# A change to a kernel

A Trainium2 kernel in raw Bass. Each change is traced through the code before it is run; then its result is given, and at the end why.

## The inputs

From the reference program:

~~~python
kernel_name = 'mk_seq_postln_d1_jaxref_r4_386a6e'
_drawn_inputs = setup_inputs
def setup_inputs(seed: int=0):
    np.random.seed(seed)
    _w = jnp.asarray
    def _L0_attn_setup():
        import jax, jax.numpy as jnp
        import numpy as np
        B, N, D = (2, 1024, 512)
        H, DH, W = (8, 128, 128)
        SCALE = 8.0
        def _l2norm(t):
            return t / jnp.maximum(jnp.linalg.norm(t, axis=-1, keepdims=True), 1e-12)
        key = jax.random.key(seed)
        ks = jax.random.split(key, 5)
        return {'x': jax.random.normal(ks[0], (B, N, D), jnp.float32), 'Wq': jax.random.normal(ks[1], (H * DH, D), jnp.float32) * 0.02, 'Wkv': jax.random.normal(ks[2], (2 * H * DH, D), jnp.float32) * 0.02, 'q_scale': jnp.ones((DH,), jnp.float32), 'k_scale': jnp.ones((DH,), jnp.float32), 'Wg': jax.random.normal(ks[3], (H, D), jnp.float32) * 0.02, 'bg': jnp.zeros((H,), jnp.float32), 'Wo': jax.random.normal(ks[4], (D, H * DH), jnp.float32) * 0.02}
    _L0_attn_in = _L0_attn_setup()
    def _L0_ffn_setup():
        import jax, jax.numpy as jnp
        import numpy as np
        B, S, DIM = (2, 512, 512)
        INTER = 256
        E = 8
        K = 2
        N_SHARED = 1
        ROUTE_SCALE = 1.0
        key = jax.random.key(seed)
        ks = jax.random.split(key, 8)
        s_in = 1.0 / np.sqrt(DIM)
        s_hid = 1.0 / np.sqrt(INTER)
        return {'x': jax.random.normal(ks[0], (B, S, DIM), dtype=jnp.float32), 'gate_w': jax.random.normal(ks[1], (E, DIM), dtype=jnp.float32) * s_in, 'w1': jax.random.normal(ks[2], (E, INTER, DIM), dtype=jnp.float32) * s_in, 'w2': jax.random.normal(ks[3], (E, DIM, INTER), dtype=jnp.float32) * s_hid, 'w3': jax.random.normal(ks[4], (E, INTER, DIM), dtype=jnp.float32) * s_in, 'ws1': jax.random.normal(ks[5], (N_SHARED * INTER, DIM), dtype=jnp.float32) * s_in, 'ws2': jax.random.normal(ks[6], (DIM, N_SHARED * INTER), dtype=jnp.float32) * s_hid, 'ws3': jax.random.normal(ks[7], (N_SHARED * INTER, DIM), dtype=jnp.float32) * s_in}
    _L0_ffn_in = _L0_ffn_setup()
    _d = {'L0_attn_x': _L0_attn_in['x'], 'L0_attn_Wq': _L0_attn_in['Wq'], 'L0_attn_Wkv': _L0_attn_in['Wkv'], 'L0_attn_q_scale': _L0_attn_in['q_scale'], 'L0_attn_k_scale': _L0_attn_in['k_scale'], 'L0_attn_Wg': _L0_attn_in['Wg'], 'L0_attn_bg': _L0_attn_in['bg'], 'L0_attn_Wo': _L0_attn_in['Wo'], 'L0_ffn_gate_w': _L0_ffn_in['gate_w'], 'L0_ffn_w1': _L0_ffn_in['w1'], 'L0_ffn_w2': _L0_ffn_in['w2'], 'L0_ffn_w3': _L0_ffn_in['w3'], 'L0_ffn_ws1': _L0_ffn_in['ws1'], 'L0_ffn_ws2': _L0_ffn_in['ws2'], 'L0_ffn_ws3': _L0_ffn_in['ws3']}
    _x0 = _d['L0_attn_x']
    _d['L0_attn_x'] = jax.random.normal(jax.random.fold_in(jax.random.key(seed), 1), (4, 1024, 512), dtype=_x0.dtype)
    del _x0
    return _d
def setup_inputs(seed=0):
    import zlib
    import numpy as np
    out = dict(_drawn_inputs(seed))
    spreads = {'L0_attn_q_scale': (1.0, 0.6), 'L0_attn_k_scale': (1.0, 0.6), 'L0_attn_bg': (0.0, 0.8)}
    factors = {'L0_attn_Wq': 2.705, 'L0_attn_Wg': 5.837}
    for name, (base, spread) in spreads.items():
        noise = np.random.default_rng([zlib.crc32(name.encode()), seed]).standard_normal(out[name].shape)
        drawn = base * np.exp(spread * noise) if base else spread * noise
        out[name] = jnp.asarray(drawn.astype(out[name].dtype))
    for name, factor in factors.items():
        out[name] = (out[name] * factor).astype(out[name].dtype)
    return out
~~~

## The kernel

This version passes the check below. Parts that the changes do not touch are left out, as marked.

~~~python
from contextlib import ExitStack
import concourse.bass as bass
from concourse import mybir
ALU = mybir.AluOpType
ACT = mybir.ActivationFunctionType
F32 = mybir.dt.float32
F32R = mybir.dt.float32r
U32 = mybir.dt.uint32
I32 = mybir.dt.int32
AX_X = mybir.AxisListType.X
P = 128
D = 512
DC = D // P
H = 8
T = 4096
NT = T // P
BLOCKS = 8
E = 8
I = 256
IC = I // P
EPS = 1e-5
BIG = 1e38
GRP = 512
HPG = GRP // P
NX = (2 * T + E * (P - 1)) // P
NX += NX % 2
# ... lines 27 to 32 stand in the diff
    slot_d = nc.dram_tensor("slot_d", [NX * P, 2], F32, kind="Internal").ap()
    eo_d = nc.dram_tensor("eo_d", [2 * T + NX * P, D], F32, kind="Internal").ap()
    z_d = nc.dram_tensor("z_d", [T, D], F32, kind="Internal").ap()
    with ExitStack() as ctx:
        def sem(name):
            return ctx.enter_context(nc.semaphore(name))
        def sbuf(stack, name, shape, dt=F32):
            return stack.enter_context(nc.sbuf_tensor(name, shape, dt))
        bank = [ctx.enter_context(nc.psum_tensor(f"bank{i}", [P, GRP], F32)) for i in range(8)]
        psA, psS, psT, psO, psY = bank[0:2], bank[2:4], bank[4:6], bank[6], bank[7]
        ident = sbuf(ctx, "ident", [P, P])
        logits = sbuf(ctx, "logits", [P, NT, 2 * E])
        rstd = sbuf(ctx, "rstd", [P, 1])
        nhalf = sbuf(ctx, "nhalf", [P, HPG])
        bn6 = sbuf(ctx, "bn6", [P, 6])
        mv = sbuf(ctx, "mv", [P, 2])
        vareps = sbuf(ctx, "vareps", [P, 1])
        rec = sbuf(ctx, "rec", [P, NT, 2, 2])
        slot_u = sbuf(ctx, "slot_u", [P, 2, NT], U32)
        idx_u = sbuf(ctx, "idx_u", [P, NX], U32)
        dst_u = sbuf(ctx, "dst_u", [P, NX], U32)
        slot_f = sbuf(ctx, "slot_f", [P, 2, NX])
# ... lines 55 to 69 stand in the diff
        prevm = sbuf(sa, "prevm", [P, P])
        flag = sbuf(sa, "flag", [P, NT // 2])
        mask = sbuf(sa, "mask", [P, 2, 2, P])
        xt = sbuf(sa, "xt", [P, 2, DC, P])
        xh = sbuf(sa, "xh", [P, 2, DC, P], F32R)
        xl = sbuf(sa, "xl", [P, 2, DC, P], F32R)
        xr = sbuf(sa, "xr", [P, 2, D])
        sq = sbuf(sa, "sq", [P, GRP])
        ssum = sbuf(sa, "ssum", [P, HPG])
        ssmax = sbuf(sa, "ssmax", [P, HPG])
        rnorm = sbuf(sa, "rnorm", [P, HPG])
        qkn = sbuf(sa, "qkn", [P, 4, GRP])
        qT = sbuf(sa, "qT", [P, H, P])
        kT = sbuf(sa, "kT", [P, 2, H, P])
        vv = sbuf(sa, "vv", [P, 2, H, P])
        pp = sbuf(sa, "pp", [P, H, 2 * P])
# ... lines 86 to 92 stand in the diff
        gs = sbuf(sa, "gs", [P, H])
        pT = sbuf(sa, "pT", [P, HPG, 2 * P])
        oh = sbuf(sa, "oh", [P, H, P], F32R)
        ol = sbuf(sa, "ol", [P, H, P], F32R)
        x2h = sbuf(sa, "x2h", [P, DC, P], F32R)
        x2l = sbuf(sa, "x2l", [P, DC, P], F32R)
        stage = [pp[:, :, :].rearrange("p h (a c) -> p (h a c)", c=GRP // 2).rearrange("p (c n) -> p c n", n=GRP),
                 kT[:, :, :, :].rearrange("p s h d -> p (s h d)").rearrange("p (c n) -> p c n", n=GRP)]
        stage += [passing[:, i, :, :] for i in range(4)]
        sa.close()
        sb = ExitStack()
        s3 = ExitStack()
# ... lines 105 to 126 left out
        sbuf(s1, "to_the_last_two_experts", [P, ((E - 2) * IC * GRP * 4 - used) // 4])
        fs = sbuf(s1, "fs", [P, DC, GRP])
        s1.close()
        w2e = sbuf(sb, "w2e", [P, E, IC, GRP])
        sh13h = sbuf(sb, "sh13h", [P, DC, GRP], F32R)
        sh13l = sbuf(sb, "sh13l", [P, DC, GRP], F32R)
        sh2 = sbuf(sb, "sh2", [P, IC, GRP])
        bx = sbuf(sb, "bx", [P, 2, D])
        bh = sbuf(sb, "bh", [P, 2, DC, P], F32R)
        bl = sbuf(sb, "bl", [P, 2, DC, P], F32R)
# ... lines 137 to 145 left out
        w13h = sbuf(sb, "w13h", [P, E, DC, GRP], F32R)
        w13l = sbuf(sb, "w13l", [P, E, DC, GRP], F32R)
# ... lines 148 to 153 left out
        w_in = [sem(f"w_in{i}") for i in range(6)]
        w_hi = sem("w_hi")
        w_lo = sem("w_lo")
        wg_split = sem("wg_split")
        qks_s = sem("qks_s")
        xt_in = [sem(f"xt_in{i}") for i in range(2)]
        xr_in = [sem(f"xr_in{i}") for i in range(2)]
        x_hi = sem("x_hi")
        x_lo = sem("x_lo")
        proj = sem("proj")
        sq_s = sem("sq_s")
        ss_s = sem("ss_s")
# ... lines 166 to 172 stand in the diff
        tr_s = sem("tr_s")
        trev = sem("trev")
        sim_s = sem("sim_s")
        mask_s = sem("mask_s")
        masked = sem("masked")
        nmx_s = sem("nmx_s")
        exp_s = sem("exp_s")
        gden_s = sem("gden_s")
        gs_s = sem("gs_s")
        pn_s = sem("pn_s")
        pt_s = sem("pt_s")
        ptev = sem("ptev")
# ... lines 185 to 188 left out
        res_s = sem("res_s")
# ... lines 190 to 233 left out
        wres_s = sem("wres_s")
        eo_out = [sem(f"eo_out{i}") for i in range(2)]
        exo_out = [sem(f"exo_out{i}") for i in range(2)]
        g_in = [sem(f"g_in{i}") for i in range(2)]
        z_in = [sem(f"z_in{i}") for i in range(2)]
        y_s = sem("y_s")
        fbn = sem("fbn")
        fmv = sem("fmv")
        fve = sem("fve")
        frs = sem("frs")
        fnm = sem("fnm")
        o_s = sem("o_s")
# ... lines 246 to 253 stand in the diff
            return 7 * s + PROJ.index(name) + 1
        NW = 8
        def in_steps(eng, step):
            for s in range(4):
                step(s, s % 2)
            with eng.Fori(2, NT // 2) as i:
                step(2 * i, 0, middle=True)
                step(2 * i + 1, 1, middle=True)
            step(NT, 0)
            step(NT + 1, 1)
            step(NT + 2, 0)
        def settled(eng):
# ... lines 266 to 309 left out
        def _(sp):
            sp.dma_start(xt[:, 0, :, :], xT[:, 0:P].rearrange("(c p) n -> p c n", p=P)).then_inc(xt_in[0], 16)
            for n in range(NW):
                if n >= 6:
                    sp.wait_ge(w_lo, n - 5)
                if n < 6:
                    c0 = [0, H * P, GRP, H * P + GRP, 2 * H * P, 2 * H * P + GRP][n]
                    src = wqkvT[:, c0:c0 + GRP].rearrange("(c p) n -> p c n", p=P)
                else:
                    src = woT[(n - 6) * HPG * P:(n - 5) * HPG * P, :].rearrange("(c p) n -> p c n", p=P)
                sp.dma_start(stage[n % 6], src).then_inc(w_in[n % 6], 16)
            def weights(e, n, part):
# ... lines 322 to 324 left out
                c = slice(part * DC // 2, (part + 1) * DC // 2)
# ... lines 326 to 334 left out
            def step(s, par, middle=False):
                proj_on, attn_on, out_on, route_on = stages(s, middle)
                if not middle and s == NT:
                    sp.wait_ge(proj, 7 * NT)
# ... lines 339 to 354 left out
                if out_on:
# ... lines 356 to 359 left out
                if proj_on:
# ... lines 361 to 437 left out
        def _(pool):
            def split_x(s, par, first=False):
                pool.wait_ge(xt_in[par], 8 * (s - par) + 16)
                if not first:
                    pool.wait_ge(proj, 7 * (s - 1))
                settled(pool)
                pool.tensor_copy(xh[:, par, :, :], xt[:, par, :, :]).then_inc(x_hi, 1)
                pool.wait_ge(x_hi, s + 1)
                pool.tensor_tensor(xl[:, par, :, :], xt[:, par, :, :], xh[:, par, :, :].bitcast(F32), ALU.subtract)\
# ... lines 447 to 473 left out
            def routing_constants():
                pool.wait_ge(proj, 7 * NT)
# ... lines 476 to 491 left out
            def normalise(u, g):
                pool.wait_ge(gs_s, 2 * u + g + 1)
                pool.wait_ge(exp_s, 2 * u + g + 1)
                pool.tensor_tensor(pp[:, g * HPG:(g + 1) * HPG, :], pp[:, g * HPG:(g + 1) * HPG, :],
                                   gs[:, g * HPG:(g + 1) * HPG].unsqueeze(2).to_broadcast([P, HPG, 2 * P]),
                                   ALU.mult).then_inc(pn_s, 1)
            def step(s, par, middle=False):
                proj_on, attn_on, out_on, route_on = stages(s, middle)
                if proj_on:
                    power(4 * s, first=(not middle and s == 0))
                if attn_on:
                    normalise(s - 1, 0)
                if out_on:
                    pool.wait_ge(ve_s, s - 1)
                    pool.tensor_tensor(rstd[:, :], vareps[:, :], nhalf[:, 0:1], ALU.pow).then_inc(rstd_s, 1)
                if proj_on:
                    power(4 * s + 1)
                    power(4 * s + 2)
                if attn_on:
                    normalise(s - 1, 1)
                if proj_on:
# ... lines 513 to 555 left out
            def step(q, q0, half):
                if q0 % 2 and q0 < 2 * POOL_SPLITS:
# ... lines 558 to 560 left out
                    pool.tensor_tensor(w13l[:, e, :, :].rearrange("p a c n -> p (a c) n"), fs[:, :, :],
                                       w13h[:, e, :, :].rearrange("p a c n -> p (a c) n").bitcast(F32),
                                       ALU.subtract).then_inc(f_lo, 1)
# ... lines 564 to 577 left out
        def _(act):
            act.dma_start(wgs[:, 0, :, :], wgT.rearrange("(c p) n -> p c n", p=P)).then_inc(wg_in, 16)
            act.dma_start(wgs[:, 1, :, :], gateT.rearrange("(c p) n -> p c n", p=P)).then_inc(wg_in, 16)
            act.dma_start(bgb[:, :], bg.partition_broadcast(P)).then_inc(small_in, 16)
            act.dma_start(qks[:, :], qs.rearrange("(p a) -> p a", a=1)).then_inc(small_in, 16)
            act.dma_start(ksc[:, :], ks.rearrange("(p a) -> p a", a=1)).then_inc(small_in, 16)
            def weight_high(n):
                act.wait_ge(w_in[n % 6], 16 * (n // 6 + 1))
                if n < 6:
                    c0 = QKV_COLS[W_LOADS[n]]
                    dst = wh[:, :, c0:c0 + GRP]
                else:
                    act.wait_ge(w_lo, 6)
                    dst = woh[:, (n - 6) * HPG:(n - 5) * HPG, :]
# ... lines 592 to 598 stand in the diff
                act.activation(dst, fs[:, :, :], ACT.Copy).then_inc(f_hi, 1)
            def split_b(q, q0):
                par = q0 % 2
                act.wait_ge(tx_s, q + 1)
                if q0 >= 2:
                    act.wait_ge(h_s, q - 1)
                act.activation(bh[:, par, :, :], bank[par][:, :], ACT.Copy).then_inc(bx_hi, 1)
            def squares(s, j, n, first=False):
                act.wait_ge(proj, projected(s, PROJ_QK[j]))
                if not first:
                    act.wait_ge(ss_s, n)
                act.activation(sq[:, :], psA[j % 2][:, :], ACT.Square).then_inc(sq_s, 1)
            def heads_T(u, g, par, middle):
# ... lines 612 to 614 left out
                act.activation(qT[:, g * HPG:(g + 1) * HPG, :], psT[0][:, :], ACT.Copy, scale=qks[:, 0:1])\
# ... lines 616 to 619 left out
                act.activation(kT[:, par, g * HPG:(g + 1) * HPG, :], psT[1][:, :], ACT.Copy).then_inc(trev, 1)
            def exps(u, g):
                act.wait_ge(nmx_s, 2 * u + g + 1)
                for h in range(g * HPG, (g + 1) * HPG):
                    ins = act.activation(pp[:, h, :], pp[:, h, :], ACT.Exp, bias=nmx[:, h:h + 1],
                                         accum_out=esum[:, h:h + 1])
                ins.then_inc(exp_s, 1)
            def p_T(u, g, first):
                for b in range(2):
                    act.wait_ge(pt_s, 4 * u + 2 * g + b + 1)
                    if b == 0 and not first:
                        act.wait_ge(pv_s, 2 * u + g)
                    act.activation(pT[:, 2 * b:2 * b + 2, :], psT[b][:, :], ACT.Copy).then_inc(ptev, 1)
            def o_high(u, g, first):
                act.wait_ge(pv_s, 2 * u + g + 1)
                if not first:
                    act.wait_ge(wo_s, u)
                act.activation(oh[:, g * HPG:(g + 1) * HPG, :], psO[:, :], ACT.Copy).then_inc(o_hi, 1)
            def v_copy(s, g, par, wait):
# ... lines 639 to 646 stand in the diff
                first = not middle and s == 0
                u_first = not middle and s == 1
                if proj_on:
                    squares(s, 0, 4 * s, first=first)
                if first:
                    for n in (2, 3, 4):
                        weight_high(n)
                        squares(0, n - 1, n - 1)
                    for n in (5, 6, 7):
                        weight_high(n)
                    v_copy(0, 0, 0, False)
                if attn_on:
                    heads_T(u, 0, 1 - par, middle)
                if attn_on:
                    exps(u, 0)
                    heads_T(u, 1, 1 - par, middle)
                if proj_on and not first:
                    squares(s, 1, 4 * s + 1)
                    squares(s, 2, 4 * s + 2)
                if attn_on:
                    exps(u, 1)
                if proj_on and not first:
                    squares(s, 3, 4 * s + 3)
                if attn_on:
                    p_T(u, 0, u_first)
                    o_high(u, 0, u_first)
                if proj_on and not first:
                    v_copy(s, 0, par, attn_on)
                if attn_on:
                    p_T(u, 1, False)
                    o_high(u, 1, u_first)
                if not middle and s == NT:
                    split_w(sh13h[:, :, :], 0)
                    split_b(0, 0)
                if out_on:
                    act.wait_ge(x2t_s, w + 1)
                    if middle or w >= 1:
                        act.wait_ge(lg_s, w)
                    act.activation(x2h[:, :, :], psT[0][:, :], ACT.Copy).then_inc(x2_hi, 1)
                if proj_on:
                    v_copy(s, 1, par, attn_on)
                    act.wait_ge(z_read, s + 1)
                    if attn_on:
                        act.wait_ge(gden_s, 2 * s)
                    act.activation(ez[:, :], zb[:, :], ACT.Exp, scale=-1.0).then_inc(ez_s, 1)
            in_steps(act, step)
            phase_a_over(act)
            act.wait_ge(rt, 3)
            act.activation(wide_t[1][:, :, :], wide_t[0][:, :, :], ACT.Exp).then_inc(rt_exp, 1)
            def combine(c, c0):
                if 2 <= c0 <= PAIRS + 1:
                    b = c0 % 2
                    act.wait_ge(fnm, c - 1)
                    for k in range(2):
                        if c0 >= 3:
                            act.wait_ge(o_out[k], 16 * (c - 2))
                        act.activation(oo[:, k, :], z_of(c - 2, c0 - 2)[:, k, :], ACT.Identity, bias=nm2[:, b, k:k + 1],
                                       scale=rs2[:, b, k:k + 1]).then_inc(o_s, 1)
            def step(q, q0, half):
                par = q0 % 2
                if q0 + 1 < NQ:
                    split_b(q + 1, q0 + 1)
                if q0 >= 1:
# ... lines 710 to 712 left out
                    act.activation(gT[:, 1 - par, :, :], bank[4 + 1 - par][:, 0:I], ACT.Copy).then_inc(gt_s, 1)
# ... lines 714 to 718 left out
                if q0 >= 1 and kind(q0 - 1) == "ex":
                    act.wait_ge(eo_s, q)
                    act.wait_ge(*stored(q - 3, q0 - 3))
                    act.activation(eo[:, 1 - par, :], bank[6 + 1 - par][:, :], ACT.Copy,
                                   scale=slot_w[:, bass.ds(row(q - 1, q0 - 1), 1)]).then_inc(wres_s, 1)
# ... lines 724 to 731 left out
        def _(pe):
            def turn_tokens(q, q0):
# ... lines 734 to 738 left out
                for c in range(DC):
                    mm = pe.transpose(bank[par][:, c * P:(c + 1) * P], bx[:, par, c * P:(c + 1) * P], ident[:, :])
                mm.then_inc(tx_s, 1)
# ... lines 742 to 745 left out
            def hidden(q, q0):
# ... lines 747 to 759 left out
                for c in range(DC):
                    for k, (a, b) in enumerate(((bh, hi), (bh, lo), (bl, hi))):
                        mm = pe.matmul(bank[2 + par][:, :], a[:, par, c, :], b[:, c, :], start=(c == 0 and k == 0),
                                       stop=(c == DC - 1 and k == 2))
                mm.then_inc(h_s, 1)
            def turn_g(q, q0):
# ... lines 766 to 769 left out
                for m in range(IC):
                    mm = pe.transpose(bank[4 + par][:, m * P:(m + 1) * P], gg[:, par, m * P:(m + 1) * P], ident[:, :])
                mm.then_inc(tg_s, 1)
            def expert_out(q, q0):
# ... lines 774 to 782 left out
                    pe.wait_ge(w2_in, 16 * E)
                if kind(q0) == "ex":
                    w2 = w2e[:, bass.ds(expert_at(row(q, q0)), 1), :, :].rearrange("p a c n -> p (a c) n")
                else:
                    w2 = sh2[:, :, :]
                for m in range(IC):
                    mm = pe.matmul(bank[6 + par][:, :], gT[:, par, m, :], w2[:, m, :], start=(m == 0), stop=(m == IC - 1))
                mm.then_inc(eo_s, 1)
            def count_choices():
                pe.wait_ge(b_const, 7)
                pe.wait_ge(rt, M_STEP)
                for n, sums in enumerate((tri, ones)):
# ... lines 795 to 832 stand in the diff
                if wait_read:
                    pe.wait_ge(v_s, 2 * NT)
                    pe.wait_ge(lg_read, v)
# ... lines 836 to 842 stand in the diff
                for b in range(2):
                    pe.wait_ge(scaled, 4 * u + 2 * g + b + 1)
                    if g == 1:
                        pe.wait_ge(trev, 4 * u + b + 1)
                    elif b == 0 and first is None:
                        pe.wait_ge(x2_lo, u - 1)
                        pe.wait_ge(ptev, 4 * u)
                    elif not first:
                        pe.wait_ge(ptev, 4 * u)
                    for h in range(HPG):
                        mm = pe.transpose(psT[b][:, h * P:(h + 1) * P], qkn[:, 2 * g + b, h * P:(h + 1) * P],
                                          ident[:, :])
                    mm.then_inc(tr_s, 1)
            def scores(u, g, first):
# ... lines 857 to 859 left out
                for b in range(2):
                    if not (first and g == 0):
                        pe.wait_ge(masked, 8 * u + 4 * (g - 1) + 2 * b + 2)
                    for hh in range(2):
                        h = g * HPG + 2 * b + hh
                        mm = pe.matmul(psS[b][:, hh * 2 * P:(hh + 1) * 2 * P], qT[:, h, :], kT[:, :, h, :],
                                       start=True, stop=True)
                    mm.then_inc(sim_s, 1)
            def turn_p(u, g):
                pe.wait_ge(pn_s, 2 * u + g + 1)
                for b in range(2):
# ... lines 871 to 874 left out
                    for hh in range(2):
                        for k in range(2):
                            mm = pe.transpose(psT[b][:, (2 * hh + k) * P:(2 * hh + k + 1) * P],
                                              pp[:, g * HPG + 2 * b + hh, k * P:(k + 1) * P], ident[:, :])
                    mm.then_inc(pt_s, 1)
            def values(u, g, first):
                pe.wait_ge(ptev, 4 * u + 2 * g + 2)
                pe.wait_ge(v_s, 2 * u + g + 1)
                if not (first and g == 0):
                    pe.wait_ge(o_lo, 2 * u + g)
                for hh in range(HPG):
                    for k in range(2):
# ... lines 887 to 898 stand in the diff
                                       stop=(h == H - 1 and k == 2))
                mm.then_inc(wo_s, 1)
            def turn_x2(w, par):
                pe.wait_ge(x2_s, w + 1)
                for c in range(DC):
                    mm = pe.transpose(psT[0][:, c * P:(c + 1) * P], xr[:, par, c * P:(c + 1) * P], ident[:, :])
                mm.then_inc(x2t_s, 1)
            def step(s, par, middle=False):
                proj_on, attn_on, out_on, route_on = stages(s, middle)
                u, w = s - 1, s - 2
                first = not middle and s == 0
                u_first = not middle and s == 1
                w_first = not middle and s == 2
                if not middle and s == NT + 1:
                    pe.wait_ge(v_s, 2 * NT)
                    turn_tokens(0, 0)
                if u_first:
                    pe.wait_ge(consts, 11)
                if proj_on:
# ... lines 918 to 931 stand in the diff
                if attn_on:
                    turn_qk(u, 1, u_first)
                if proj_on:
                    project(s, "k0", par, first, route_on)
                if attn_on:
                    scores(u, 1, u_first)
                if proj_on:
                    project(s, "q1", par, first)
                    project(s, "k1", par, first)
                if attn_on:
                    turn_p(u, 0)
                if proj_on:
                    project(s, "v0", par, first)
                if attn_on:
                    values(u, 0, u_first)
# ... lines 947 to 952 stand in the diff
                    if attn_on:
                        pe.wait_ge(ptev, 4 * u + 4)
                    turn_x2(w, par)
            in_steps(pe, step)
            pe.wait_ge(lg_read, NT)
            def step(q, q0, half):
                if q0 == S1 - 3:
                    pe.wait_ge(tok_in, 16)
                    pe.wait_ge(gt_s, S1 - 4)
                    for n in range(2):
                        pe.transpose(bank[SLOT_BANK][:, I + n * NX:I + (n + 1) * NX], slot_t[:, :, n], ident[0:NX, 0:NX])\
# ... lines 964 to 974 left out
            tile_steps(pe, step)
        @block.vector
        def _(dve):
            dve.memset(vv[:, 1, :, :], 0.0).then_inc(kv_clear, 1)
            def weight_low(n):
                dve.wait_ge(w_hi, n + 1)
                if n < 6:
                    c0 = QKV_COLS[W_LOADS[n]]
                    hi, lo = wh[:, :, c0:c0 + GRP], wl[:, :, c0:c0 + GRP]
                else:
                    hi, lo = (q[:, (n - 6) * HPG:(n - 5) * HPG, :] for q in (woh, wol))
# ... lines 986 to 992 stand in the diff
            dve.scalar_tensor_tensor(out=qks[:, :], in0=qks[:, :], scalar=8.0, in1=ksc[:, :],
                                     op0=ALU.mult, op1=ALU.mult).then_inc(qks_s, 1)
            def split_w(dst, hi, n):
                dve.wait_ge(f_hi, n + 1)
                dve.tensor_tensor(dst, fs[:, :, :], hi.bitcast(F32), ALU.subtract).then_inc(f_lo, 1)
            def split_b(q, q0):
                par = q0 % 2
                dve.wait_ge(bx_hi, q + 1)
                dve.tensor_tensor(bl[:, par, :, :].rearrange("p c n -> p (c n)"), bank[par][:, :],
                                  bh[:, par, :, :].rearrange("p c n -> p (c n)").bitcast(F32), ALU.subtract)\
                   .then_inc(bx_lo, 1)
            def sums(s, j, first=False):
# ... lines 1005 to 1008 left out
                dve.tensor_reduce(ssum[:, :], sq[:, :].rearrange("p (h d) -> p h d", d=P), AX_X, ALU.add)\
# ... lines 1010 to 1014 left out
            def scale(s, j, attn_on):
                n = 4 * s + j
                dve.wait_ge(rn_s, n + 1)
                if attn_on:
                    dve.wait_ge(tr_s, 4 * (s - 1) + j + 1)
                dve.tensor_tensor(qkn[:, j, :].rearrange("p (h d) -> p h d", d=P),
                                  psA[j % 2][:, :].rearrange("p (h d) -> p h d", d=P),
                                  rnorm[:, :].unsqueeze(2).to_broadcast([P, HPG, P]), ALU.mult).then_inc(scaled, 1)
            def mask_max(u, g, upar, first):
                for b in range(2):
# ... lines 1025 to 1029 left out
                    for hh in range(2):
                        h = g * HPG + 2 * b + hh
                        dve.tensor_tensor_reduce(
                            pp[:, h, :], psS[b][:, hh * 2 * P:(hh + 1) * 2 * P],
                            mask[:, upar, :, :].rearrange("p k j -> p (k j)"), 1.0, -3e38, ALU.add, ALU.max,
                            mx[:, h:h + 1]).then_inc(masked, 1)
                dve.wait_ge(masked, 8 * u + 4 * g + 4)
                dve.tensor_scalar(nmx[:, g * HPG:(g + 1) * HPG], mx[:, g * HPG:(g + 1) * HPG], -1.0, None, ALU.mult)\
                   .then_inc(nmx_s, 1)
            def gate_scale(u, g, first):
                c = slice(g * HPG, (g + 1) * HPG)
                dve.wait_ge(exp_s, 2 * u + g + 1)
                if g == 0:
                    dve.wait_ge(ez_s, u + 1)
                dve.scalar_tensor_tensor(out=gden[:, c], in0=ez[:, c], scalar=1.0, in1=esum[:, c],
                                         op0=ALU.add, op1=ALU.mult).then_inc(gden_s, 1)
                dve.wait_ge(gden_s, 2 * u + g + 1)
                if not first:
                    dve.wait_ge(pn_s, 2 * (u - 1) + g + 1)
                dve.reciprocal(gs[:, c], gden[:, c]).then_inc(gs_s, 1)
            def o_low(u, g):
                dve.wait_ge(o_hi, 2 * u + g + 1)
                dve.tensor_tensor(ol[:, g * HPG:(g + 1) * HPG, :].rearrange("p h d -> p (h d)"), psO[:, :],
# ... lines 1053 to 1067 stand in the diff
                    weight_low(j + 2)
# ... lines 1069 to 1074 stand in the diff
            def layernorm_stats(src, n, bn, m, v, prev):
                dve.bn_stats(bn6[:, :], src).then_inc(bn, 1)
                dve.wait_ge(bn, n + 1)
                settled(dve)
                dve.bn_aggr(mv[:, :], bn6[:, :]).then_inc(m, 1)
                dve.wait_ge(m, n + 1)
                if prev:
                    dve.wait_ge(prev, n)
                dve.tensor_scalar(vareps[:, :], mv[:, 1:2], EPS, None, ALU.add).then_inc(v, 1)
            def step(s, par, middle=False):
                proj_on, attn_on, out_on, route_on = stages(s, middle)
                u, w = s - 1, s - 2
                first = not middle and s == 0
                u_first = not middle and s == 1
                w_first = not middle and s == 2
                if first:
                    first_tile()
                    return
                if proj_on:
                    sums(s, 0)
                    scale(s, 0, attn_on)
                if route_on:
# ... lines 1097 to 1104 stand in the diff
                if out_on:
                    dve.wait_ge(wo_s, w + 1)
                    dve.wait_ge(xr_in[par], 8 * (w - par) + 16)
                    dve.tensor_tensor(xr[:, par, :], psY[:, :], xr[:, par, :], ALU.add).then_inc(res_s, 1)
                    dve.wait_ge(res_s, w + 1)
                    layernorm_stats(xr[:, par, :], w, bn_s, mv_s, ve_s, None if w_first else rstd_s)
                    dve.wait_ge(rstd_s, w + 1)
                    dve.tensor_scalar(xr[:, par, :], xr[:, par, :], mv[:, 0:1], rstd[:, 0:1], ALU.subtract, ALU.mult)\
                       .then_inc(x2_s, 1)
                if proj_on:
                    sums(s, 1)
                if attn_on:
                    mask_max(u, 1, 1 - par, u_first)
                if proj_on:
                    scale(s, 1, attn_on)
                    sums(s, 2)
                    scale(s, 2, attn_on)
                if attn_on:
                    gate_scale(u, 1, u_first)
                if proj_on:
                    sums(s, 3)
# ... lines 1126 to 1131 stand in the diff
                    if not w_first:
                        dve.wait_ge(lg_s, w)
                    dve.tensor_tensor(x2l[:, :, :].rearrange("p c n -> p (c n)"), psT[0][:, :],
                                      x2h[:, :, :].rearrange("p c n -> p (c n)").bitcast(F32), ALU.subtract)\
                       .then_inc(x2_lo, 1)
                if not middle and s == NT:
                    split_w(sh13l[:, :, :], sh13h[:, :, :], 0)
                    split_b(0, 0)
            in_steps_dve(dve, step, mask, prevm, flag, masked, mask_s)
            phase_a_over(dve)
            dve.wait_ge(b_const, 7)
            shifted, scores_e, left, first_e, second_e, both_e, work = (w[:, :, :] for w in wide_t)
            wide = [P, NT, E]
            route_step = [0]
            def chained(ins):
                route_step[0] += 1
                ins.then_inc(rt, 1)
                dve.wait_ge(rt, route_step[0])
            def per_tile(ap):
                return ap.unsqueeze(2).to_broadcast(wide)
            chained(dve.tensor_tensor(shifted, logits[:, :, 0:E], logits[:, :, E:2 * E], ALU.add))
            chained(dve.tensor_reduce(r_m[:, :], shifted, AX_X, ALU.max))
            chained(dve.tensor_tensor(shifted, shifted, per_tile(r_m[:, :]), ALU.subtract))
            dve.wait_ge(rt_exp, 1)
            chained(dve.tensor_reduce(r_m[:, :], scores_e, AX_X, ALU.add))
# ... lines 1157 to 1159 left out
            for k, chosen in enumerate((first_e, second_e)):
# ... lines 1161 to 1165 left out
                if k == 0:
                    chained(dve.scalar_tensor_tensor(out=left, in0=chosen, scalar=-2.0, in1=scores_e,
                                                     op0=ALU.mult, op1=ALU.add))
            chained(dve.tensor_tensor(both_e, first_e, second_e, ALU.add))
            assert route_step[0] == M_STEP
            for k, chosen in enumerate((first_e, second_e)):
                chained(dve.tensor_tensor(work, scores_e, chosen, ALU.mult))
                chained(dve.tensor_reduce(rec[:, :, k, 1], work, AX_X, ALU.add))
# ... lines 1174 to 1176 left out
            def count_runs():
# ... lines 1178 to 1181 left out
                chained(dve.tensor_tensor_scan(flat(inc), flat(carry), flat(tot), 0.0, ALU.mult, ALU.add))
                chained(dve.tensor_tensor(tot[:, :, :], inc[:, :, :], tot[:, :, :], ALU.subtract))
            def place_runs():
                chained(dve.tensor_scalar(small_i[:, 0, :], inc[:, :, NT - 1], float(P - 1), None, ALU.add))
                chained(dve.tensor_scalar(small_i[:, 1, :], small_i[:, 0, :], 7, None, ALU.arith_shift_right))
                chained(dve.tensor_copy(small[:, 0, :], small_i[:, 1, :]))
                chained(dve.tensor_tensor_scan(small[:, 1, :], ones[:, 0:E], small[:, 0, :], 0.0, ALU.mult, ALU.add))
                chained(dve.tensor_tensor(small[:, 2, :], small[:, 1, :], small[:, 0, :], ALU.subtract))
                chained(dve.tensor_scalar(small[:, 3, :], small[:, 2, :], float(P), None, ALU.mult))
            def place_tokens():
                chained(dve.tensor_tensor(work, before, tot[:, :, :].rearrange("p e t -> p t e"), ALU.add))
                chained(dve.tensor_tensor(work, work, small[:, 3, :].unsqueeze(1).to_broadcast(wide), ALU.add))
                for k, chosen in enumerate((first_e, second_e)):
                    chained(dve.tensor_tensor(left, work, chosen, ALU.mult))
                    chained(dve.tensor_reduce(r_m[:, :], left, AX_X, ALU.add))
                    chained(dve.tensor_copy(slot_u[:, k, :], r_m[:, :]))
            def place_experts():
# ... lines 1199 to 1201 left out
                chained(dve.tensor_reduce(slot_f[:, 0, :], jx[:, :, :], AX_X, ALU.add))
                chained(dve.tensor_scalar(expert_of[:, :], slot_f[:, 0, :], float(E - 1), None, ALU.min))
                dve.sem_inc(slots_s, 1)
            def slot_contents():
# ... lines 1206 to 1210 left out
                chained(dve.tensor_tensor(slot_f[:, 0, :], slot_f[:, 0, :], slot_f[:, 1, :], ALU.subtract))
                chained(dve.tensor_scalar(idx_u[:, :], slot_f[:, 0, :], float(T - 1), None, ALU.min))
                dve.sem_inc(idx_s, 1)
            def total(c, c0):
                b = c0 % 2
                dve.wait_ge(g_in[b], 16 * (c - b) + 32)
                dve.tensor_tensor(ga[:, b, :, :], ga[:, b, :, :], gb[:, b, :, :], ALU.add).then_inc(y_s, 1)
# ... lines 1218 to 1223 left out
                dve.tensor_tensor(z, z, ga[:, b, :, :], ALU.add).then_inc(y_s, 1)
# ... lines 1225 to 1236 left out
                dve.tensor_scalar(ve2[:, :], mv2[:, b, :, 1], EPS, None, ALU.add).then_inc(fve, 1)
# ... lines 1238 to 1249 left out
            def step(q, q0, half):
# ... lines 1251 to 1267 left out
                if q0 >= 1 and kind(q0 - 1) == "sh":
# ... lines 1269 to 1278 left out
                    dve.tensor_tensor(on, bank[6 + 1 - par][:, :].unsqueeze(1), on, ALU.add).then_inc(res_s2, 1)
# ... lines 1280 to 1288 left out
def in_steps_dve(dve, step, mask, prevm, flag, masked, mask_s):
    def set_mask(s, i, first=False):
        if not first:
            dve.wait_ge(masked, 8 * (s - 1))
        dve.tensor_scalar(mask[:, 0, 1, :], prevm[:, :], flag[:, bass.ds(i, 1)], None, ALU.add).then_inc(mask_s, 1)
# ... lines 1294 to 1339 left out
~~~

## The check

Each version is built for the chip and then run in the instruction-level simulator with its race detector on. The run must end, and the outputs must be finite and agree with the reference within bounds. A version can fail by a data race, a semaphore race, a deadlock, NaN or inf, wrong values, a read of memory that it has not written, or a refusal by the build. The simulator fills memory that was never written with NaN and refuses most reads of bytes that still belong to an earlier tile.

## Change 1, to the kernel above

~~~diff
--- before.py
+++ after.py
@@ -27,6 +27,7 @@
 S1 = 22
 POOL_SPLITS = 2
 NQ = NX + NT
+NCOL = 3 * H * P + H
 NSC = 2 * NT
 def block_kernel(nc, x, xT, wqkvT, woT, wgT, bg, qs, ks, gateT, w13T, w2T, out):
     x2_d = nc.dram_tensor("x2_d", [T, D], F32, kind="Internal").ap()
@@ -55,15 +56,15 @@
         slot_w = sbuf(ctx, "slot_w", [P, NX])
         expert_of = sbuf(ctx, "expert_of", [P, NX], I32)
         sa = ExitStack()
-        wh = sbuf(sa, "wh", [P, DC, 3 * H * P], F32R)
-        wl = sbuf(sa, "wl", [P, DC, 3 * H * P], F32R)
+        wh = sbuf(sa, "wh", [P, DC, NCOL], F32R)
+        wl = sbuf(sa, "wl", [P, DC, NCOL], F32R)
         sw = ExitStack()
         passing = sbuf(sw, "passing", [P, 4, DC, GRP])
         sw.close()
         woh = sbuf(sa, "woh", [P, H, D], F32R)
         wol = sbuf(sa, "wol", [P, H, D], F32R)
         wgs = sbuf(sa, "wgs", [P, 2, DC, E])
-        wgp = sbuf(sa, "wgp", [P, 2, DC, 2, E], F32R)
+        wgp = sbuf(sa, "wgp", [P, DC, 2, E], F32R)
         bgb = sbuf(sa, "bgb", [P, H])
         qks = sbuf(sa, "qks", [P, 1])
         ksc = sbuf(sa, "ksc", [P, 1])
@@ -86,7 +87,6 @@
         mx = sbuf(sa, "mx", [P, H])
         nmx = sbuf(sa, "nmx", [P, H])
         esum = sbuf(sa, "esum", [P, H])
-        zt8 = sbuf(sa, "zt8", [P, H])
         zb = sbuf(sa, "zb", [P, H])
         ez = sbuf(sa, "ez", [P, H])
         gden = sbuf(sa, "gden", [P, H])
@@ -166,7 +166,6 @@
         ssmax_s = sem("ssmax_s")
         rn_s = sem("rn_s")
         scaled = sem("scaled")
-        z_half = sem("z_half")
         z_read = sem("z_read")
         ez_s = sem("ez_s")
         v_s = sem("v_s")
@@ -246,8 +245,10 @@
         o_out = [sem(f"o_out{i}") for i in range(2)]
         turns = {e.engine: sem(f"turns{n}") for n, e in enumerate((nc.sync, nc.gpsimd, nc.vector, nc.tensor))}
         block = ctx.enter_context(nc.Block())
-        PROJ = ["q0", "z", "k0", "q1", "k1", "v0", "v1"]
-        QKV_COLS = {"q0": 0, "k0": H * P, "q1": GRP, "k1": H * P + GRP, "v0": 2 * H * P, "v1": 2 * H * P + GRP}
+        PROJ = ["q0", "k0", "q1", "k1", "v0", "v1", "v2"]
+        QKV_COLS = {"q0": 0, "k0": H * P, "q1": GRP, "k1": H * P + GRP, "v0": 2 * H * P, "v1": 2 * H * P + GRP,
+                    "v2": 2 * H * P + GRP + GRP // 2}
+        QKV_WIDTH = {"v1": GRP // 2, "v2": GRP // 2 + H}
         PROJ_QK = ["q0", "k0", "q1", "k1"]
         W_LOADS = ["q0", "k0", "q1", "k1", "v0", "v1"]
         def projected(s, name):
@@ -592,7 +593,8 @@
                 act.activation(dst, stage[n % 6], ACT.Copy).then_inc(w_hi, 1)
             weight_high(0)
             act.wait_ge(wg_in, 32)
-            act.activation(wgp[:, :, :, 0, :], wgs[:, :, :, :], ACT.Copy).then_inc(wg_split, 1)
+            act.activation(wh[:, :, 3 * H * P:NCOL], wgs[:, 0, :, :], ACT.Copy)
+            act.activation(wgp[:, :, 0, :], wgs[:, 1, :, :], ACT.Copy).then_inc(wg_split, 1)
             weight_high(1)
             def split_w(dst, n):
                 act.wait_ge(fs_in, 32 * n + 32)
@@ -639,8 +641,12 @@
                 act.wait_ge(proj, projected(s, f"v{g}"))
                 if wait:
                     act.wait_ge(pv_s, 2 * (s - 1) + g + 1)
-                act.activation(vv[:, par, g * HPG:(g + 1) * HPG, :], psA[g][:, :], ACT.Copy)\
-                   .then_inc(v_s, 1)
+                if g == 0:
+                    act.activation(vv[:, par, 0:HPG, :], psA[0][:, :], ACT.Copy).then_inc(v_s, 1)
+                    return
+                act.activation(vv[:, par, HPG:HPG + 2, :], psA[1][:, 0:GRP // 2], ACT.Copy)
+                act.wait_ge(proj, projected(s, "v2"))
+                act.activation(vv[:, par, HPG + 2:H, :], psY[:, 0:GRP // 2], ACT.Copy).then_inc(v_s, 1)
             def step(s, par, middle=False):
                 proj_on, attn_on, out_on, route_on = stages(s, middle)
                 u, w = s - 1, s - 2
@@ -795,38 +801,34 @@
                     pe.matmul(bank[7][:, n * NT * E:(n + 1) * NT * E], sums[:, :],
                               wide_t[5][:, :, :].rearrange("p t e -> p (t e)"), start=True, stop=True)\
                       .then_inc(counts, 1)
-            def project(s, name, par, first, route_on=False):
-                b = psA[0 if name in ("q0", "q1", "v0") else 1]
+            def project(s, name, par, first, route_on=False, s_out=False):
+                b = psY if name == "v2" else psA[0 if name in ("q0", "q1", "v0") else 1]
+                n = QKV_WIDTH.get(name, GRP)
                 if name == "q0":
                     pe.wait_ge(x_lo, s + 1)
                     if not first:
                         pe.wait_ge(v_s, 2 * s - 1)
                 if name == "k0":
-                    pe.wait_ge(z_read, s + 1)
+                    if not first:
+                        pe.wait_ge(v_s, 2 * s)
                     if route_on:
                         pe.wait_ge(lg_read, s - 2)
                 if name in ("q1", "k1"):
                     pe.wait_ge(scaled, 4 * s + PROJ_QK.index(name) - 1)
                 if name in ("v0", "v1"):
                     pe.wait_ge(scaled, 4 * s + 3 + int(name[1]))
-                if first:
+                if name == "v2":
+                    if s_out:
+                        pe.wait_ge(res_s, s - 1)
+                    if first:
+                        pe.wait_ge(wg_split, 2)
+                if first and name != "v2":
                     pe.wait_ge(w_lo, W_LOADS.index(name) + 1)
-                cols = slice(QKV_COLS[name], QKV_COLS[name] + GRP)
+                cols = slice(QKV_COLS[name], QKV_COLS[name] + n)
                 for c in range(DC):
                     for k, (a, wt) in enumerate(((xh, wh), (xh, wl), (xl, wh))):
-                        mm = pe.matmul(b[:, :], a[:, par, c, :], wt[:, c, cols], start=(c == 0 and k == 0),
+                        mm = pe.matmul(b[:, 0:n], a[:, par, c, :], wt[:, c, cols], start=(c == 0 and k == 0),
                                        stop=(c == DC - 1 and k == 2))
-                mm.then_inc(proj, 1)
-            def gates(s, par, first):
-                if first:
-                    pe.wait_ge(wg_split, 2)
-                else:
-                    pe.wait_ge(v_s, 2 * s)
-                for c in range(DC):
-                    for k, a in enumerate((xh, xl)):
-                        mm = pe.matmul(psA[1][:, 0:2 * H], a[:, par, c, :],
-                                       wgp[:, 0, c, :, :].rearrange("p a e -> p (a e)"),
-                                       start=(c == 0 and k == 0), stop=(c == DC - 1 and k == 1))
                 mm.then_inc(proj, 1)
             def router(v, wait_read):
                 pe.wait_ge(x2_lo, v + 1)
@@ -836,7 +838,7 @@
                 for c in range(DC):
                     for k, a in enumerate((x2h, x2l)):
                         mm = pe.matmul(psA[1][:, 2 * E:4 * E], a[:, c, :],
-                                       wgp[:, 1, c, :, :].rearrange("p a e -> p (a e)"),
+                                       wgp[:, c, :, :].rearrange("p a e -> p (a e)"),
                                        start=(c == 0 and k == 0), stop=(c == DC - 1 and k == 1))
                 mm.then_inc(lg_s, 1)
             def turn_qk(u, g, first):
@@ -887,12 +889,15 @@
                         mm = pe.matmul(psO[:, hh * P:(hh + 1) * P], vv[:, k, g * HPG + hh, :],
                                        pT[:, hh, k * P:(k + 1) * P], start=(k == 0), stop=(k == 1))
                 mm.then_inc(pv_s, 1)
-            def project_out(w, first):
+            def project_out(w, first, gated):
                 pe.wait_ge(o_lo, 2 * w + 2)
                 if not first:
                     pe.wait_ge(res_s, w)
                 else:
                     pe.wait_ge(w_lo, NW)
+                if gated:
+                    pe.wait_ge(z_read, w + 2)
+                    pe.wait_ge(v_s, 2 * w + 4)
                 for h in range(H):
                     for k, (a, b) in enumerate(((oh, woh), (oh, wol), (ol, woh))):
                         mm = pe.matmul(psY[:, :], a[:, h, :], b[:, h, :], start=(h == 0 and k == 0),
@@ -918,14 +923,14 @@
                     project(s, "q0", par, first)
                 if attn_on:
                     turn_qk(u, 0, None if (middle or s >= 3) else u_first)
-                if proj_on:
-                    gates(s, par, first)
                 if route_on:
+                    if proj_on:
+                        pe.wait_ge(v_s, 2 * s)
                     router(s - 3, not proj_on)
                 if attn_on:
                     scores(u, 0, u_first)
                 if out_on:
-                    project_out(w, w_first)
+                    project_out(w, w_first, gated=(middle or w + 1 < NT))
                 if not middle and s == NT + 1:
                     pe.wait_ge(masked, 8 * NT)
                     hidden(0, 0)
@@ -947,6 +952,7 @@
                     turn_p(u, 1)
                 if proj_on:
                     project(s, "v1", par, first)
+                    project(s, "v2", par, first, s_out=out_on)
                 if attn_on:
                     values(u, 1, u_first)
                 if out_on:
@@ -986,7 +992,9 @@
                 dve.tensor_tensor(lo, stage[n % 6], hi.bitcast(F32), ALU.subtract).then_inc(w_lo, 1)
             weight_low(0)
             dve.wait_ge(wg_split, 1)
-            dve.tensor_tensor(wgp[:, :, :, 1, :], wgs[:, :, :, :], wgp[:, :, :, 0, :].bitcast(F32), ALU.subtract)\
+            dve.tensor_tensor(wl[:, :, 3 * H * P:NCOL], wgs[:, 0, :, :], wh[:, :, 3 * H * P:NCOL].bitcast(F32),
+                              ALU.subtract)
+            dve.tensor_tensor(wgp[:, :, 1, :], wgs[:, 1, :, :], wgp[:, :, 0, :].bitcast(F32), ALU.subtract)\
                .then_inc(wg_split, 1)
             weight_low(1)
             dve.wait_ge(small_in, 48)
@@ -1053,15 +1061,12 @@
                                   oh[:, g * HPG:(g + 1) * HPG, :].rearrange("p h d -> p (h d)").bitcast(F32),
                                   ALU.subtract).then_inc(o_lo, 1)
             def add_gate(s, first=False):
-                dve.wait_ge(proj, projected(s, "z"))
+                dve.wait_ge(proj, projected(s, "v2"))
                 if not first:
                     dve.wait_ge(ez_s, s)
-                dve.tensor_tensor(zt8[:, :], psA[1][:, 0:H], bgb[:, :], ALU.add).then_inc(z_half, 1)
-                dve.wait_ge(z_half, s + 1)
-                dve.tensor_tensor(zb[:, :], psA[1][:, H:2 * H], zt8[:, :], ALU.add).then_inc(z_read, 1)
+                dve.tensor_tensor(zb[:, :], psY[:, GRP // 2:GRP // 2 + H], bgb[:, :], ALU.add).then_inc(z_read, 1)
             def first_tile():
                 sums(0, 0, True)
-                add_gate(0, True)
                 for j in range(4):
                     if j > 0:
                         sums(0, j)
@@ -1069,6 +1074,7 @@
                     scale(0, j, False)
                 weight_low(6)
                 weight_low(7)
+                add_gate(0, True)
                 dve.wait_ge(w_lo, NW)
                 dve.memset(kT[:, 1, :, :], 0.0).then_inc(kv_clear, 1)
                 dve.wait_ge(consts, 11)
@@ -1097,8 +1103,6 @@
                     dve.wait_ge(lg_s, s - 2)
                     dve.tensor_copy(logits[:, bass.ds(s - 3, 1), :], psA[1][:, 2 * E:4 * E].unsqueeze(1))\
                        .then_inc(lg_read, 1)
-                if proj_on:
-                    add_gate(s)
                 if attn_on:
                     mask_max(u, 0, 1 - par, u_first)
                     gate_scale(u, 0, u_first)
@@ -1126,6 +1130,9 @@
                     scale(s, 3, attn_on)
                 if attn_on:
                     o_low(u, 0)
+                if proj_on:
+                    add_gate(s)
+                if attn_on:
                     o_low(u, 1)
                 if out_on:
                     dve.wait_ge(x2_hi, w + 1)
~~~

### Trace

1. Hunks in order.
- `NCOL = 3*H*P + H` = 3080. `wh`, `wl` grow from 3072 to 3080 columns. `wgp` loses its leading 2. `zt8` and semaphore `z_half` go.
- `PROJ` drops "z" and appends "v2"; `QKV_COLS["v2"]` and `QKV_WIDTH` are new.
- ACT: the gate weights' high part goes to `wh[:, :, 3072:3080]`, the router's to `wgp`.
- `v_copy` g=1 reads psA[1] and then psY.
- PE: `project` takes "v2" into psY, `gates` is gone, k0 and router waits change, and `project_out` takes `gated`.
- DVE: the `wl` gate columns are written, and `add_gate` reads psY and moves late.

2. Space. `wh` and `wl` each gain 4*8*4 = 128 B per partition; `wgp` falls from 512 to 256 B; `zt8` frees 32 B. The total falls by 32 B. `passing` is 32 KiB and `woh`+`wol` 32 KiB, so both shift by 256 B together. `w2e` through `bl` sum to 32+8+8+4+4+4+4 = 64 KiB, while `wh`+`wl` now span 96.25 KiB. Where s3 and `used` place other buffers is left out, but the dead region only widened.

3. Columns. v1 starts at 2048+512 = 2560, width 256: heads 4 and 5. v2 starts at 2816, width 264, and ends at 3080 = NCOL: heads 6, 7 and 8 gate columns. `v_copy` puts psA[1][0:256] in `vv` heads 4:6 and psY[0:256] in 6:8. `add_gate` reads psY[:, 256:264]. All agree. A 264-column fp32 output is 1056 B, inside one 2 KiB bank.

4. Who writes the gate columns before v2(0)? ACT writes wh[3072:3080] after `wg_in` 32, then `wgp` high with `wg_split` 1. DVE waits for 1, writes the `wl` columns, then `wgp` low with `wg_split` 2. The first of each pair has no increment. ACT and DVE are strict FIFO queues, and the increment belongs to the later instruction; `exps` likewise publishes four `esum` columns on its last instruction. PE waits `wg_split` 2 for v2(0). The V columns need `w_lo` 6, which v1(0) already took as `W_LOADS.index("v1") + 1`. Shapes [P,4,8] match on both sides.

5. Numerics. The gate is now xh*wh + xh*wl + xl*wh; only xl*wl is gone, a second-order residue, as for Q and K. `bgb` is added once. The result is still tokens by heads.

6. Counts. PE issues q0, k0, q1, k1, v0, v1, v2: seven increments, in `PROJ` order. projected(0,"k0") = 2, projected(0,"v2") = 7. `proj >= 7*NT` now ends on v2, the last reader of `wh`/`wl`, so overlaying them stays ordered. `split_x(s)` waiting for 7(s-1) covers v2(s-2), the last reader of that xh half.

7. psA[1] after the removal of `gates`. That block held wait v_s 2s, and k0 held z_read s+1. Now k0 waits v_s 2s for s>0, covering the psA[1] copy, issued before the incrementing copy on ACT. The router writes psA[1] before k0, so does it have its own wait? With projection on: `pe.wait_ge(v_s, 2 * s)`; otherwise 2*NT through `wait_read`. k0 still waits lg_read s-2. Nothing of z is left in psA[1].

8. psY, trips by hand.
- s=0: v2(0) writes. ACT reads (v_s 2), DVE reads (z_read 1).
- s=1: v2(1) has s_out False and no z_read wait. Is it ordered after `add_gate(0)`? ACT waits z_read 1 at the end of step 0, then runs squares(1,0), which leads through sums and scale to scaled 5; PE q1(1) waits scaled 5. The DVE's queue order says the same. k0(1) took v_s 2. Ordered.
- s=2: project_out(0) waits z_read 2 and v_s 4, so tile 1's reads are done. v2(2) waits res_s 1, DVE's read of psY.
- Middle s: project_out(s-2) waits z_read s and v_s 2s; v2(s) waits res_s s-1.
- s=NT: w+1 = NT-1, gated, counts NT and 2NT, both reached. s=NT+1: not gated, and no v2 came since.
Each start=True write therefore follows all reads of the previous contents.

9. Deadlock? In step 0 DVE runs four scales, weight_low(6) and (7), then waits proj 7. PE v2(0) needs only scaled 4, w_lo 6 and wg_split 2. ACT finishes its weight_highs before v_copy. In a middle step DVE waits for v2(s) after o_low(u,0). PE reaches v2 after values(u,0), turn_p(u,1) and v1; turn_p needs `pn_s`, fed by gate_scale(u,1), earlier on DVE. v2's res_s s-1 also comes earlier on DVE. values(u,1) needs o_lo 2u+1, already issued before add_gate. ACT's v_copy(s,1) follows x2_hi, whose turn_x2 comes after v2 on PE, with no circle back. ACT then waits z_read s+1, whose add_gate waits only v2 and ez_s s. No cycle.

10. `zb` and `ez`. add_gate(s) overwrites `zb` after ez_s s, the previous Exp. ACT overwrites `ez` after gden_s 2s, both halves of tile s-1. gate_scale(u,0) waits ez_s u+1. Closed.

11. Can two engines be in psY together? After proj 7s+7, ACT reads columns 0:256 and DVE 256:264; no semaphore orders them. These are both reads, so no bytes conflict, but the Trainium skill's PSUM page says ScalarE and VectorE reads of one bank and quadrant collide on silicon even at disjoint columns. In a middle step DVE normally reads right after v2, while ACT first runs o_high(u,1) and the x2 copy; in tile 0 both may start near the same signal. This is a real hardware hazard. Whether the check's simulator counts read against read is not shown by any printed line. It stays the one open place.

12. Weighing. Writes against reads on psY, psA[1], `zb` and the weights are all ordered, the counts match and the values agree. The riskiest new access is v2 writing psY between output projections, closed by `res_s, s - 1` on one side and `z_read, w + 2` with `v_s, 2 * w + 4` on the other. The forecast is a pass, with the unordered ACT and DVE reads of bank 7 as the main way to fail, as a bank conflict.

Verdict before the run: it passes the check (chance of passing: 66 in 100).

### Result

The version failed with a data race.

~~~text
PsumBankConflict: PSUM bank conflict (core 0): Activation READ(bank7) and the earlier DVE READ(bank7) both use PSUM bank 7, partitions 0-31, and nothing orders them: the earlier instruction is DVE instruction #25 and engine Activation is only synchronized with DVE instructions through #22.
Prior Instruction I-5625 : DVE TensorTensor wait:S[proj]>=7 out=[dt.float32@zb_set:[[8, 128], [1, 8]]] in=[dt.float32@bank7_set+256:[[512, 128], [1, 8]], dt.float32@bgb_set:[[8, 128], [1, 8]]] op=AluOpType.add  update:S[z_read]++1
Current Instruction I-1423 : ACT Activation wait:S[proj]>=7 out=[dt.float32@vv_set+768:[[2048, 128], [1, 256]]] in=[dt.float32@bank7_set:[[512, 128], [1, 256]], 0, 1, 0] func=ActivationFunctionType.Copy  update:S[v_s]++1
~~~

## Trying a fix

Step 11 found this fault. In tile 0, ACT's `[1, 256]` copy of bank 7 and DVE's `[1, 8]` add at `bank7_set+256` both wait only `proj` 7, and ACT knows DVE only through #22, before #25. ACT needs `z_read` before the copy, since `add_gate` never waits for that copy.

~~~diff
--- before.py
+++ after.py
@@ -647,4 +647,5 @@
                 act.activation(vv[:, par, HPG:HPG + 2, :], psA[1][:, 0:GRP // 2], ACT.Copy)
                 act.wait_ge(proj, projected(s, "v2"))
+                act.wait_ge(z_read, s + 1)
                 act.activation(vv[:, par, HPG + 2:H, :], psY[:, 0:GRP // 2], ACT.Copy).then_inc(v_s, 1)
             def step(s, par, middle=False):
~~~

DVE's bank 7 add carries the increment to `z_read` s+1, so ACT's copy now starts after it in every tile. No circle is visible: `add_gate(s)` needs `proj` 7s+7 and `ez_s` s, neither of which needs this copy, and ACT already took the same wait right after `v_copy(s, 1)`. PE orders its bank 7 writes by `v_s`, `z_read` and `res_s`. The remaining risk is a later fault in the left-out overlays that this early stop hid. Chance of passing: 86 in 100.

The patched version passed the check.

The pass confirms the one edge: with `act.wait_ge(z_read, s + 1)` no race or deadlock was reported; the patched version was not run on a chip. It cures the fault, adding only the order that the bank rule demands. It gives up the overlap of the two `psY` reads, and `v_s` 2s+2 now also waits for `add_gate`. The later `z_read` wait in ACT's `step` is now redundant. No other place to mend shows in the printed lines.

## Why change 1 failed

The Trainium skill's PSUM page counts collisions by bank and quadrant, read against read included, and the check enforces that. Before the change the gate sat in `psA[1]`: k0 waited `z_read`, and ACT's next reads there waited for k0. `psY` had DVE as its reader. On a chip overlapping reads do harm: the page reports `PSUM_COLLISION` for ScalarE-read with VectorE-read on 20/20 executes, and mostly wrong data.

The trace in hindsight. Step 11 found the pair but left it open, and step 12 still forecast a pass. Step 11 wrote "Whether the check's simulator counts read against read is not shown by any printed line". But the check runs a race detector, and the PSUM page that step 11 itself cites includes reads against reads at disjoint columns. That was reason enough to forecast a failure.

Step 11 also leaned on timing, "In a middle step DVE normally reads right after v2, while ACT first runs". Likely spacing is not order. In a middle step the ACT chains through `x2t_s` and `pv_s` reach back no further than `x2_s` and `o_lo` 2u+1, both issued on DVE before `add_gate(s)`. The same conflict is therefore likely in later tiles; that was not run apart from tile 0.

Step 8 checked only writes against reads on `psY`; its orders hold, and the patched version passed with them unchanged. Steps 2, 3, 6 and 9 also hold on a recount.

To carry over. When a change brings another engine to a PSUM bank, list every pair of accesses by different engines that share that bank and a 32-partition quadrant, reads included and whatever the columns, and demand that semaphores order them, directly or through a chain. A common wait on the producer orders neither reader against the other.
